# A change to a kernel

A Trainium2 kernel in raw Bass. Each change is traced through the code before it is run; then its result is given, and at the end why.

## The inputs

From the reference program:

~~~python
kernel_name = 'mk_flamingo_gated_d1_seqx_r8_8a1ce5'
~~~

The reference program's inputs, by name, type and shape:

~~~text
x: float32 [128, 64, 128]
ctx_1024: float32 [128, 64, 128]
g_xattn: float32 [1]
g_ffn: float32 [1]
L0_xattn_Wq: float32 [128, 128]
L0_xattn_Wk: float32 [128, 128]
L0_xattn_Wv: float32 [128, 128]
L0_xattn_Wp: float32 [128, 128]
L0_xattn_bp: float32 [128]
L0_ffn_gate_kernel: float32 [128, 8]
L0_ffn_w0_kernel: float32 [8, 128, 256]
L0_ffn_w1_kernel: float32 [8, 128, 256]
L0_ffn_wo_kernel: float32 [8, 256, 128]
~~~

## The kernel

This version passes the check below. Parts that the changes do not touch are left out, as marked.

~~~python
from contextlib import ExitStack
import concourse.bass as bass
from concourse import mybir
F32 = mybir.dt.float32
BF16 = mybir.dt.bfloat16
F32R = mybir.dt.float32r
U32 = mybir.dt.uint32
ALU = mybir.AluOpType
ACT = mybir.ActivationFunctionType
AX_X = mybir.AxisListType.X
P = 128
NB, S, D = 128, 64, 128
H, DH = 16, 8
NT = NB * S // P
PAIRS = H // 2
E, HID = 8, 256
ET = 2 * P
CAP = NT * P + ET
SPARE = E // 2
ZROWS = E * CAP + SPARE * ET
ROW = D + 2
EARLY = 3 * NT // 4
NFULL = 2 * EARLY * P // ET - (E - 1)
NET = (2 * NT + E - 1 + 1) // 2
NEARLY = (2 * EARLY + E - 1 + 1) // 2
PIECES = 2 * (NET - NFULL)
NTAB = NFULL + PIECES
SEG = 3 * E
NOWHERE = 2 * NT * P
EPS = 1e-5
SCALE = float(DH) ** -0.5
VW = 2 * (DH + 1)
VPAD = 64
VROW = (PAIRS - 1) * VW + VPAD
HALF = H // 2 * S
XW = D + E
class Tile:
    def __init__(self, unroll, turn, k):
        self.unroll, self.turn, self.k = unroll, turn, k
        self.val = k if turn is None else unroll * turn + k
    @property
    def lap(self):
        return self.k // self.unroll + (0 if self.turn is None else self.turn)
    def buf(self, n):
        return self.k % n
    def __add__(self, n):
        return Tile(self.unroll, self.turn, self.k + n)
class Pipeline:
    def __init__(self, tiles, behind, ahead, unroll, steady, turns):
        self.tiles, self.unroll, self.steady, self.turns = tiles, unroll, steady, turns
        self.first, self.last = -ahead, tiles - 1 + behind
    def at(self, step, off):
        turn, u = step
        if turn is None:
            return Tile(self.unroll, None, u + off) if 0 <= u + off < self.tiles else None
        return Tile(self.unroll, turn, self.steady + u + off)
    def run(self, eng, body, since=None, until=None):
        for t in range(self.first if since is None else since, self.steady):
            body((None, t))
        with eng.Fori(0, self.turns) as turn:
            for u in range(self.unroll):
                body((turn, u))
        for t in range(self.steady + self.unroll * self.turns, (self.last if until is None else until) + 1):
            body((None, t))
ATT_PE = Pipeline(NT, behind=2, ahead=5, unroll=8, steady=6, turns=5)
ATT_DVE = Pipeline(NT, behind=2, ahead=5, unroll=8, steady=7, turns=5)
ATT_ACT = Pipeline(NT, behind=6, ahead=1, unroll=8, steady=11, turns=5)
ATT_POOL = Pipeline(NT, behind=5, ahead=5, unroll=8, steady=10, turns=5)
EXPERTS = Pipeline(NET, behind=1, ahead=2, unroll=8, steady=18, turns=2)
SCATTERS = Pipeline(NET, behind=1, ahead=2, unroll=8, steady=26, turns=3)
CHUNK = 4
NCHUNK, CHUNKS_EARLY = NT // CHUNK, EARLY // CHUNK
COMBINE_AT = NET + 1 - CHUNKS_EARLY
def static(step, n):
    return step[0] is None and step[1] == n
def wait_for(eng, sem, t, back=0, per=1, part=None):
    v = per * (t.val - back) + (per if part is None else part + 1)
    if isinstance(v, int) and v <= 0:
        return
    eng.wait_ge(sem, v)
def wait_slot(eng, sems, t, per, back=0):
    n = len(sems)
    lap = t.k // n + (0 if t.turn is None else t.turn * (t.unroll // n))
    v = per * (lap + 1 - back // n)
    if isinstance(v, int) and v <= 0:
        return
    eng.wait_ge(sems[t.buf(n)], v)
def carry(eng):
    eng.nop(nofuse=True)
def flamingo_block(nc, A, out):
    with ExitStack() as ctx:
        def sb(name, shape, dt=F32):
            return ctx.enter_context(nc.sbuf_tensor(name, shape, dt))
        def ps(name, banks=1):
            return ctx.enter_context(nc.psum_tensor(name, [P, banks, 512] if banks > 1 else [P, 512], F32))
        def sem(name):
            return ctx.enter_context(nc.semaphore(name))
        xres = sb("xres", [P, NT, D])
        cring = sb("cring", [P, 4, D])
        xring = sb("xring", [P, 4, D])
        x1r = sb("x1r", [P, 4, XW])
        ident = sb("ident", [P, P])
        minus = sb("minus", [P, P], F32R)
        wnat = sb("wnat", [P, 4, D])
        wT = sb("wT", [P, 3, D])
        wTg = sb("wTg", [P, XW])
        idg = sb("idg", [P, XW])
        cosT = sb("cosT", [P, D])
        sinT = sb("sinT", [P, D])
        hmask = sb("hmask", [P, 4])
        gcol = sb("gcol", [P, 2])
        tg = sb("tg", [P, 2])
        bp = sb("bp", [P, D])
        bpc = sb("bpc", [P, 1])
        bpg = sb("bpg", [P, XW])
# ... lines 116 to 122 left out
        st1, st2 = sb("st1", [P, 2, 6]), sb("st2", [P, 2, 6])
# ... lines 124 to 140 left out
        zp = sb("zp", [P, 4, 2, ROW])
        top = sb("top", [P, 4, 8])
        idx = sb("idx", [P, 4, 8], U32)
# ... lines 144 to 151 left out
        before = sb("before", [P, 4, E], BF16)
# ... lines 153 to 161 left out
        psO = ps("psO")
# ... lines 163 to 166 left out
        minus_ready = sem("minus_ready")
        wT_ps, wT_sb, tanh_ready, bias_ready = sem("wT_ps"), sem("wT_sb"), sem("tanh_ready"), sem("bias_ready")
        logit_ps, logit_ready, bpc_in = sem("logit_ps"), sem("logit_ready"), sem("bpc_in")
        wp_in, turns_in, wp_ps = sem("wp_in"), sem("turns_in"), sem("wp_ps")
        st1_done, mv1_done, ve_done, rs_done, nm_done = sem("st1_done"), sem("mv1_done"), sem("ve_done"), sem("rs_done"), sem("nm_done")
        xc_ps, xc_sb = sem("xc_ps"), sem("xc_sb")
        q_ps, kv_ps, q_sb, rope_done = sem("q_ps"), sem("kv_ps"), sem("q_sb"), sem("rope_done")
        v9_done, kT_ps, k_sb = sem("v9_done"), sem("kT_ps"), sem("k_sb")
        s_ps, mx_done = [sem(f"s_ps{h}") for h in range(2)], [sem(f"mx_done{h}") for h in range(2)]
        shift_ps, exp_done = [sem(f"shift_ps{h}") for h in range(2)], [sem(f"exp_done{h}") for h in range(2)]
        p_ps, p_sb = [sem(f"p_ps{h}") for h in range(2)], [sem(f"p_sb{h}") for h in range(2)]
        pv_ps, rden_done, on_done = sem("pv_ps"), sem("rden_done"), sem("on_done")
        oT_ps, oT_sb, attn_ps, x1_done = sem("oT_ps"), sem("oT_sb"), sem("attn_ps"), sem("x1_done")
        st2_done, mv2_done, wq_step, gate_ps, gate_ready, wo_ready = sem("st2_done"), sem("mv2_done"), sem("wq_step"), sem("gate_ps"), sem("gate_ready"), sem("wo_ready")
        zn_done, lg_sb = sem("zn_done"), sem("lg_sb")
        kvr_done, top_done, idf_done = sem("kvr_done"), sem("top_done"), sem("idf_done")
        oh_done, gap_done, gaps_done, egap_done, chosen_done = sem("oh_done"), sem("gap_done"), sem("gaps_done"), sem("egap_done"), sem("chosen_done")
        before_done, place_ps = sem("before_done"), sem("place_ps")
        weight_done, place_done, hit_done, dest_done = sem("weight_done"), sem("place_done"), sem("hit_done"), sem("dest_done")
        tok_done, route_ready, pad_ready, spare_out = sem("tok_done"), sem("route_ready"), sem("pad_ready"), sem("spare_out")
        row_out = [sem(f"row_out{i}") for i in range(4)]
        x1_out = [sem(f"x1_out{i}") for i in range(2)]
        pad = sb("pad", [P, 2, ROW])
        cnt = sb("cnt", [P, E])
        ntu = sb("ntu", [P, 2, E], U32)
        early = sb("early", [P, 2, E], U32)
        ntf = sb("ntf", [P, E])
        ecnt = sb("ecnt", [P, E])
        ecu = sb("ecu", [P, 2, E], U32)
        ecf = sb("ecf", [P, E])
        seg_len = sb("seg_len", [P, SEG])
        seg_row = sb("seg_row", [P, SEG + 1])
        seg_step = sb("seg_step", [P, SEG])
        seg_end = sb("seg_end", [P, SEG])
# ... lines 201 to 233 left out
        def one(ap, t):
            return ap[:, t.val, :] if isinstance(t.val, int) else ap[:, bass.ds(t.val, 1), :].squeeze(1)
        def two(ap, t):
            return ap[:, t.val:t.val + 2, :] if isinstance(t.val, int) else ap[:, bass.ds(t.val, 2), :]
        def rows_in(eng, t):
            if t.turn is None and t.k == 0:
                eng.wait_ge(first_in, 32)
            else:
                wait_for(eng, tiles_in, t + (1 - t.buf(2)), per=16)
        def pad_list(eng, e):
            row = eng.value_load(padrow[0:1, e:e + 1], min_val=0, max_val=ZROWS - ET)
            eng.dma_start(lists[bass.ds(row, ET), :].rearrange("(p h) c -> p h c", h=2), pad[:, :, :]).then_inc(filled, 16)
        def late(t):
            return t.turn is None and t.k >= NFULL
        def entry(t, h):
            if late(t):
                k = NFULL + 2 * (t.k - NFULL) + h
                return slice(k, k + 1)
            return slice(t.val, t.val + 1) if isinstance(t.val, int) else bass.ds(t.val, 1)
        def rows_there(eng, t):
            if late(t):
                slot = range(t.buf(8), t.k + 1, 8)
                eng.wait_ge(z_in[t.buf(8)], sum(32 if n >= NFULL else 16 for n in slot))
            else:
                wait_slot(eng, z_in, t, 16)
        def expert(eng, t, h=0):
            return eng.value_load(table[0:1, 0, entry(t, h)], min_val=0, max_val=E - 1)
        yy = sb("yy", [P, 4, CHUNK, 2, D])
        y_in = [sem(f"y_in{i}") for i in range(4)]
        sum_done, total_done, out_done = sem("sum_done"), sem("total_done"), sem("out_done")
        EARLY_READY, LATE_READY = 11, 23
        r_d = results.rearrange("(c i p j) d -> p c i (j d)", j=2, i=CHUNK, p=P)
        xr_c = xres[:, :, :].rearrange("p (c i) d -> p c i d", i=CHUNK)
        o_c = o_d.rearrange("p (c i) d -> p c i d", i=CHUNK)
        with nc.Block() as block:
            @block.sync
            def _(sp):
                def scattered(t):
                    wait_for(sp, ve_done, t, back=-4)
                def load_ready(t):
                    wait_for(sp, tiles_in, t, back=1, per=16)
                    carry(sp)
                    wait_for(sp, xc_ps, t + 1, back=4)
                    wait_for(sp, st1_done, t + 1, back=4)
                def load(t):
                    carry(sp)
                    sp.dma_start(xring[:, t.buf(4):t.buf(4) + 2, :], two(x_d, t)).then_inc(tiles_in, 16)
                    sp.dma_start(cring[:, t.buf(4):t.buf(4) + 2, :], two(c_d, t)).then_inc(tiles_in, 16)
                def keep(t):
                    carry(sp)
                    sp.dma_start(two(xres, t), x1r[:, t.buf(4):t.buf(4) + 2, 0:D]).then_inc(x1_out[t.buf(4) // 2], 16)
                sp.dma_start(wnat[:, 0, :], A["L0_xattn_Wq"]).then_inc(wq_in, 16)
                sp.dma_start(xring[:, 0, :], x_d[:, 0, :]).then_inc(first_in, 16)
                sp.dma_start(cring[:, 0, :], c_d[:, 0, :]).then_inc(first_in, 16)
                sp.dma_start(cosT[:, :], A["rope_cos"]).then_inc(turns_in, 16)
                sp.dma_start(sinT[:, :], A["rope_sin"]).then_inc(turns_in, 16)
                sp.dma_start(xring[:, 1, :], x_d[:, 1, :]).then_inc(tiles_in, 16)
                sp.dma_start(cring[:, 1, :], c_d[:, 1, :]).then_inc(tiles_in, 16)
                sp.dma_start(hmask[:, :], A["head_mask"]).then_inc(tables_in, 16)
                sp.dma_start(gatew[:, :], A["L0_ffn_gate_kernel"]).then_inc(gate_in, 16)
                sp.dma_start(gcol[:, 0:1], A["g_xattn"].unsqueeze(0).broadcast_to([P, 1])).then_inc(gains_in, 16)
                sp.dma_start(gcol[:, 1:2], A["g_ffn"].unsqueeze(0).broadcast_to([P, 1])).then_inc(gains_in, 16)
                sp.dma_start(bp[:, :], A["L0_xattn_bp"].unsqueeze(0).broadcast_to([P, D])).then_inc(bpc_in, 16)
                sp.dma_start(bpc[:, :], A["L0_xattn_bp"].unsqueeze(1)).then_inc(bpc_in, 16)
                for t in range(2, 8, 2):
                    load_ready(Tile(4, None, t))
# ... lines 300 to 302 left out
                for e in range(E):
                    sp.dma_start(wo[:, e, :, :], A["L0_ffn_wo_kernel"][e].rearrange("(k h) d -> h k d", k=2)).then_inc(experts_in, 16)
                sp.wait_ge(e_const, 8)
                for n in range(SPARE):
                    sp.dma_start(lists[E * CAP + n * ET:E * CAP + (n + 1) * ET, :].rearrange("(p h) c -> p h c", h=2), pad[:, :, :]).then_inc(spare_out, 16)
                with sp.Fori(2, NT // 4) as turn:
                    for u in (0, 2):
                        wait_for(sp, x1_done, Tile(4, turn, u - 7))
                        carry(sp)
                        load_ready(Tile(4, turn, u))
                        scattered(Tile(4, turn, u - 7))
                        load(Tile(4, turn, u))
                        keep(Tile(4, turn, u - 8))
                def take(t):
                    rows = [sp.value_load(table[0:1, 1, entry(t, h)], min_val=0, max_val=ZROWS - (P if late(t) else ET))
                            for h in range(2 if late(t) else 1)]
                    wait_slot(sp, y_out, t, 32, back=8)
                    carry(sp)
                    if t.turn is not None or t.k >= 8:
                        wait_for(sp, y_sb, t, back=6)
                    carry(sp)
                    carry(sp)
                    if late(t):
                        for h in range(2):
                            sp.dma_start(zin[:, t.buf(8), h, :], lists[bass.ds(rows[h], P), :]).then_inc(z_in[t.buf(8)], 16)
                    else:
                        sp.dma_start(zin[:, t.buf(8), :, :], lists[bass.ds(rows[0], ET), :].rearrange("(p h) c -> p h c", h=2)).then_inc(z_in[t.buf(8)], 16)
                def fetch(k):
                    if k >= 4:
                        sp.wait_ge(total_done, k - 3)
                    sp.dma_start(yy[:, k % 4, :, :, :].rearrange("p i j d -> p i (j d)"), r_d[:, k, :, :]).then_inc(y_in[k % 4], 16)
                def results_out(tiles):
                    for i, n in enumerate(y_out):
                        sp.wait_ge(n, 32 * len(range(i, tiles, 8)))
                wait_for(sp, x1_done, Tile(4, None, NT - 7))
                scattered(Tile(4, None, NT - 7))
                keep(Tile(4, None, NT - 8))
                sp.wait_ge(early_table, EARLY_READY)
                for n in row_out:
                    sp.wait_ge(n, 32 * (EARLY // 4))
                for t in (0, 1):
                    take(Tile(8, None, t))
                for t in range(NT - 6, NT, 2):
                    for n in (t + 8 - NT, t + 9 - NT):
                        take(Tile(8, None, n))
                    wait_for(sp, x1_done, Tile(4, None, t + 1))
                    if t < NT - 2:
                        scattered(Tile(4, None, t + 1))
                    keep(Tile(4, None, t))
                for t in range(8, 16):
                    take(Tile(8, None, t))
                for e in range(E):
                    take(Tile(8, None, 16 + e))
                    if e == 0:
                        sp.wait_ge(late_table, 2)
                    pad_list(sp, e)
                with sp.Fori(3, NFULL // 8) as turn:
                    for u in range(8):
                        take(Tile(8, turn, u))
                for t in range(NFULL // 8 * 8, NFULL):
                    take(Tile(8, None, t))
# ... lines 364 to 379 left out
            def _(pe):
                def places(t, into):
                    wait_for(pe, chosen_done, t)
                    wait_for(pe, before_done, t, back=1)
                    wait_for(pe, place_done, t, back=4)
                    pe.matmul(into[:, 384:384 + 4 * E], lower[:, :], chosen[:, :, :], start=True, stop=False)
                    pe.matmul(into[:, 384:384 + 4 * E], allone[:, :], before[:, :, :], start=False, stop=True).then_inc(place_ps, 4)
                def count(into):
                    pe.matmul(into[:, 416:416 + E], allone[:, :], before[:, 0, :], start=True, stop=True).then_inc(count_ps, 1)
                def busy(n, into):
                    for _ in range(n):
                        pe.transpose(into, ident[:, :], ident[:, :])
                def inputs_turned(t):
                    rows_in(pe, t)
                    wait_for(pe, k_sb, t, back=3)
                    pe.transpose(psX[:, 0:P], xring[:, t.buf(4), :], ident[:, :])
                    pe.transpose(psX[:, P:2 * P], cring[:, t.buf(4), :], ident[:, :]).then_inc(xc_ps, 1)
                def keys_values(t):
                    wait_for(pe, xc_sb, t)
                    wait_for(pe, rope_done, t, back=1)
                    wait_for(pe, on_done, t, back=4)
                    pe.matmul(psK[:, 0:2 * D], xcT[:, t.buf(8), P:2 * P], wT[:, 1:3, :], start=True, stop=True).then_inc(kv_ps, 1)
                def queries(t):
                    wait_for(pe, xc_sb, t)
                    wait_for(pe, oT_sb, t, back=3)
                    pe.matmul(psO[:, 0:P], wT[:, 0, :], xcT[:, t.buf(8), 0:P], start=True, stop=True).then_inc(q_ps, 1)
                def attention_step(s):
                    def scores(t, h):
# ... lines 408 to 413 left out
                    def shift(h):
                        for g in (2 * h, 2 * h + 1):
                            last = pe.matmul(psH[h][:, g % 2, 0:256], minus[:, :],
                                             mx[:, 4 * g:4 * g + 4].unsqueeze(2).broadcast_to([P, 4, S]),
                                             start=False, stop=True, skip_group_check=True)
                        last.then_inc(shift_ps[h], 1)
                    def turn(t, h):
                        for n in range(4):
                            o = 256 + n % 2 * P
                            into = psG[:, n * P:(n + 1) * P] if h else psH[0][:, n // 2, o:o + P]
                            last = pe.transpose(into, ex[:, t.buf(2), h, n * P:(n + 1) * P], ident[:, :])
                        last.then_inc(p_ps[h], 1)
# ... lines 426 to 437 left out
                    if t := ATT_PE.at(s, 0):
                        if u := ATT_PE.at(s, 3):
                            wait_for(pe, q_sb, u)
                        wait_for(pe, oT_sb, t)
                        pe.matmul(psO[:, 368:368 + XW], xcT[:, t.buf(8), 0:P], idg[:, :], start=True, stop=False, skip_group_check=True)
                        pe.matmul(psO[:, 368:368 + XW], oT[:, t.buf(2), :], wTg[:, :], start=False, stop=True, skip_group_check=True).then_inc(attn_ps, 1)
                    if t := ATT_PE.at(s, 2):
                        wait_for(pe, mx_done[1], t)
# ... lines 446 to 453 left out
                    if static(s, -4):
# ... lines 455 to 457 left out
                        pe.matmul(psG[:, 2 * E:3 * E], wnat[:, 3, :], gatec[:, :], start=True, stop=True)
                        pe.matmul(psG[:, 3 * E:4 * E], bpc[:, 0:1].broadcast_to([P, P]), gatec[:, :], start=True, stop=True).then_inc(logit_ps, 1)
                        busy(2, psH[1][:, 1, 256:384])
                    if t := ATT_PE.at(s, 5):
# ... lines 462 to 510 left out
                def rows_turned(s):
                    if t := EXPERTS.at(s, 2):
                        rows_there(pe, t)
                        wait_for(pe, ez_sb, t, back=2)
                        for h in range(2):
                            last = pe.transpose(psZ[t.buf(2)][:, h * P:(h + 1) * P], zin[:, t.buf(8), h, 0:D], ident[:, :])
                        last.then_inc(ez_ps, 1)
# ... lines 518 to 592 left out
            @block.scalar
            def _(act):
                act.dma_start(wnat[:, 1, :], A["L0_xattn_Wk"]).then_inc(weights_in, 16)
                act.dma_start(wnat[:, 2, :], A["L0_xattn_Wv"]).then_inc(weights_in, 16)
                act.dma_start(wnat[:, 3, :], A["L0_xattn_Wp"]).then_inc(wp_in, 16)
                def half_gaps(t):
                    wait_for(act, gaps_done, t)
                    wait_for(act, weight_done, t, back=4)
                    nc.scalar.activation(egap[:, :], gaps[:, :], ACT.Tanh, scale=0.5).then_inc(egap_done, 4)
                def normalised(t):
                    wait_for(act, nm_done, t + (0 if t.buf(2) else 1))
                    wait_slot(act, row_out, t, 32, back=4)
                    nc.scalar.activation(zp[:, t.buf(4), :, 0:D], x1r[:, t.buf(4), 0:D].unsqueeze(1).broadcast_to([P, 2, D]), ACT.Identity,
                                         scale=rs[:, t.buf(4) // 2, 2 + t.buf(2):3 + t.buf(2)],
                                         bias=nmr[:, t.buf(4) // 2, t.buf(2):t.buf(2) + 1]).then_inc(zn_done, 1)
                def attention_step(s):
                    def exponentials(t, h):
                        nc.scalar.activation(ex[:, t.buf(2), h, :].rearrange("p (g c) -> p g c", g=2), psH[h][:, :, 0:256],
                                             ACT.Exp, scale=rs[:, t.buf(4) // 2, t.buf(2):t.buf(2) + 1]).then_inc(exp_done[h], 1)
                    def probabilities(t, h):
                        if h:
                            nc.scalar.copy(pT[:, t.buf(2), 1, :], psG[:, :]).then_inc(p_sb[1], 1)
                        else:
                            nc.scalar.copy(pT[:, t.buf(2), 0, :].rearrange("p (g c) -> p g c", g=2),
                                           psH[0][:, :, 256:512]).then_inc(p_sb[0], 1)
                    if t := ATT_ACT.at(s, 1):
                        wait_for(act, xc_ps, t)
                        wait_for(act, attn_ps, t, back=8)
                        nc.scalar.copy(xcT[:, t.buf(8), :], psX[:, 0:2 * P]).then_inc(xc_sb, 1)
                    if t := ATT_ACT.at(s, -2):
                        wait_for(act, shift_ps[0], t)
                        wait_for(act, p_ps[0], t, back=2)
                        wait_for(act, rs_done, t + (0 if t.buf(2) else 1))
                        exponentials(t, 0)
                    if t := ATT_ACT.at(s, -2):
                        wait_for(act, shift_ps[1], t)
                        wait_for(act, p_ps[1], t, back=2)
                        wait_for(act, rs_done, t + (0 if t.buf(2) else 1))
                        exponentials(t, 1)
                    if t := ATT_ACT.at(s, -3):
                        wait_for(act, oT_ps, t)
                        wait_for(act, attn_ps, t, back=2)
                        nc.scalar.copy(oT[:, t.buf(2), :], psO[:, P:2 * P]).then_inc(oT_sb, 1)
                    if (t := ATT_ACT.at(s, -6)) and t.buf(4) == 3:
                        half_gaps(t)
                    if t := ATT_ACT.at(s, -2):
                        wait_for(act, p_ps[0], t)
                        wait_for(act, pv_ps, t, back=2)
                        probabilities(t, 0)
                    if t := ATT_ACT.at(s, -2):
                        wait_for(act, p_ps[1], t)
                        wait_for(act, pv_ps, t, back=2)
                        probabilities(t, 1)
                    if t := ATT_ACT.at(s, 0):
                        wait_for(act, q_ps, t)
                        wait_for(act, s_ps[0], t, back=2)
                        nc.scalar.copy(qT[:, t.buf(2), :], psO[:, 0:P]).then_inc(q_sb, 1)
                    if t := ATT_ACT.at(s, -1):
                        wait_for(act, kvr_done, t)
                        wait_for(act, pv_ps, t, back=4)
                        for b in range(2):
                            for c in range(2):
                                src = kvr[b * S:(b + 1) * S, t.buf(2), D:2 * D] \
                                    .rearrange("p (n c w) -> p n c w", c=2, w=DH)[:, :, c, :]
                                dst = v9[c * S:(c + 1) * S, t.buf(4), b, 0:PAIRS * VW] \
                                    .rearrange("p (n c w) -> p n c w", c=2, w=DH + 1)[:, :, c, 0:DH]
                                last = nc.scalar.copy(dst, src)
                        last.then_inc(v9_done, 1)
                    if (t := ATT_ACT.at(s, -6)) and not (s[0] is None and s[1] >= NT + 2):
                        normalised(t)
                    if s[0] is None and EARLY + 3 <= s[1] < EARLY + 3 + E:
                        e = s[1] - (EARLY + 3)
                        if e == 0:
                            act.wait_ge(experts_in, 16 * (2 + E))
                        nc.scalar.activation(wo[:, e, :, :], wo[:, e, :, :], ACT.Copy, scale=tg[:, 1:2]).then_inc(wo_ready, 1)
                def weights(s):
                    if t := EXPERTS.at(s, 2):
                        e = [expert(act, t, h) for h in range(2 if late(t) else 1)]
                        wait_for(act, b_ps, t, back=2)
                        for h, n in enumerate(e):
                            last = nc.scalar.copy(wcur[:, t.buf(2), h, :, :], w01[:, bass.ds(n, 1), :, :].squeeze(1))
                        last.then_inc(w_done, 1)
                def silu(s):
                    if t := EXPERTS.at(s, 1):
                        wait_for(act, a_ps, t)
                        wait_for(act, h_done, t, back=2)
                        nc.scalar.activation(hs[:, t.buf(2), :], psA[t.buf(2)][:, :], ACT.Silu).then_inc(silu_done, 1)
# ... lines 680 to 687 left out
                def store(k):
                    act.wait_ge(total_done, k + 1)
                    act.dma_start(o_c[:, k, :, :], xr_c[:, k, :, :]).then_inc(out_done, 16)
                def experts_step(s):
                    if static(s, NFULL - 2):
# ... lines 693 to 729 left out
            def _(dve):
# ... lines 731 to 746 left out
                def gate():
                    dve.wait_ge(gate_ps, 1)
                    nc.vector.tensor_tensor(gatec[:, :], gatew[:, :], psG[:, 0:E], ALU.subtract).then_inc(gate_ready, 1)
                    nc.vector.tensor_copy(idg[:, 0:D], ident[:, :]).then_inc(logit_ready, 1)
                    dve.wait_ge(gate_ready, 1)
                    nc.vector.tensor_copy(idg[:, D:XW], gatec[:, :]).then_inc(logit_ready, 1)
# ... lines 753 to 789 left out
                def second_table(n):
                    if n == 0:
                        dve.wait_ge(count_ps, 2)
                        nc.vector.tensor_copy(cnt[:, :], psO[:, 416:416 + E]).then_inc(late_table, 1)
                        dve.wait_ge(late_table, 1)
                        nc.vector.tensor_tensor(padrow[:, :], cnt[:, :], base[:, :], ALU.add).then_inc(late_table, 1)
                        nc.vector.tensor_scalar(ntu[:, 0, :], cnt[:, :], float(P - 1), None, ALU.add).then_inc(late_table, 1)
                        nc.vector.tensor_scalar(ecu[:, 0, :], ecnt[:, :], float(P - 1), None, ALU.add).then_inc(late_table, 1)
                    if n == 1:
                        dve.wait_ge(late_table, 4)
# ... lines 800 to 805 left out
                    if n == 2:
# ... lines 807 to 809 left out
                        nc.vector.scalar_tensor_tensor(out=seg_row[:, E:2 * E], in0=seg_len[:, 0:E], scalar=float(P), in1=seg_row[:, 0:E],
                                                       op0=ALU.mult, op1=ALU.add).then_inc(late_table, 1)
                    if n == 3:
                        dve.wait_ge(late_table, 12)
                        nc.vector.scalar_tensor_tensor(out=seg_row[:, 2 * E:SEG], in0=seg_len[:, E:2 * E], scalar=float(P), in1=seg_row[:, E:2 * E],
                                                       op0=ALU.mult, op1=ALU.add).then_inc(late_table, 1)
                        nc.vector.tensor_tensor_scan(seg_end[:, :], seg_len[:, :], zeros[:, :], 0.0, ALU.add, ALU.add).then_inc(late_table, 1)
                        dve.wait_ge(late_table, 13)
                        nc.vector.tensor_tensor(seg_step[:, :], seg_row[:, 1:SEG + 1], seg_row[:, 0:SEG], ALU.subtract).then_inc(late_table, 1)
                        dve.wait_ge(late_table, 15)
                        nc.vector.scalar_tensor_tensor(out=jump[:, :], in0=seg_len[:, :], scalar=-float(P), in1=seg_step[:, :],
                                                       op0=ALU.mult, op1=ALU.add).then_inc(late_table, 1)
                    if n == 4:
                        dve.wait_ge(late_table, 16)
                        nc.vector.tensor_tensor(past[:, :, :], seg_end[:, :].unsqueeze(1).broadcast_to([P, PIECES, SEG]),
                                                tile_no[:, NFULL:NTAB].unsqueeze(2).broadcast_to([P, PIECES, SEG]), ALU.is_le).then_inc(late_table, 1)
                    if n == 5:
                        dve.wait_ge(late_table, 17)
# ... lines 828 to 831 left out
                    if n == 6:
                        dve.wait_ge(late_table, 19)
                        nc.vector.tensor_reduce(tfl[:, 0, NFULL:NTAB], hop[:, 0, :, :], AX_X, ALU.add).then_inc(late_table, 1)
                        nc.vector.tensor_reduce(tfl[:, 1, NFULL:NTAB], hop[:, 1, :, :], AX_X, ALU.add).then_inc(late_table, 1)
                    if n == 7:
                        dve.wait_ge(late_table, 21)
                        nc.vector.tensor_scalar(table[:, 0, NFULL:NTAB], tfl[:, 0, NFULL:NTAB], float(E - 1), None, ALU.min).then_inc(late_table, 1)
                        nc.vector.tensor_tensor(table[:, 1, NFULL:NTAB], tfl[:, 1, NFULL:NTAB], first_row[:, NFULL:NTAB], ALU.add).then_inc(late_table, 1)
                def rows(t, of):
                    wait_for(dve, place_ps, t)
                    nc.vector.tensor_tensor(place[:, :, :], of[:, 384:384 + 4 * E].rearrange("p (u e) -> p u e", u=4),
                                            base[:, :].unsqueeze(1).broadcast_to([P, 4, E]), ALU.add).then_inc(place_done, 4)
                def input_stats(t):
                    if t.turn is None and t.k == 1:
                        dve.wait_ge(first_in, 32)
                    rows_in(dve, t)
                    wait_for(dve, mv1_done, t, back=2)
                    for i in (1, 0):
                        carry(dve)
                        nc.vector.bn_stats(st1[:, 1 - i, :], xring[:, t.buf(4) - i, :]).then_inc(st1_done, 1)
                def means(t):
                    b = t.buf(4) // 2
                    wait_for(dve, rs_done, t, back=-4)
                    wait_for(dve, zn_done, t, back=4)
                    nc.vector.scalar_tensor_tensor(out=nmr[:, b, :], in0=mv[:, b, 2:4, 0], scalar=-1.0,
                                                   in1=rs[:, b, 2:4], op0=ALU.mult, op1=ALU.mult).then_inc(nm_done, 2)
                def hits(t):
                    wait_for(dve, place_done, t)
                    nc.vector.tensor_tensor(hit[:, :, :, :], oh[:, :, :, :],
                                            place[:, :, :].unsqueeze(2).broadcast_to([P, 4, 2, E]), ALU.mult).then_inc(hit_done, 4)
                def row_weights(t):
                    wait_for(dve, egap_done, t)
                    for i in (3, 2, 1, 0):
                        wait_slot(dve, row_out, t + -i, 32, back=4)
                    nc.vector.tensor_scalar(zp[:, :, 0, D + 1], egap[:, :], -0.5, 0.5, ALU.mult, ALU.add).then_inc(weight_done, 2)
                    nc.vector.tensor_scalar(zp[:, :, 1, D + 1], egap[:, :], 0.5, 0.5, ALU.mult, ALU.add).then_inc(weight_done, 2)
                def destinations(t):
                    wait_for(dve, hit_done, t)
                    with nc.allow_low_precision(reason="a row's number: whole and below 2**24"):
                        nc.vector.tensor_reduce(dest[:, :, :], hit[:, :, :, :], AX_X, ALU.add).then_inc(dest_done, 4)
                def attention_step(s):
                    def maxima(h):
                        nc.vector.tensor_reduce(mx[:, 8 * h:8 * h + 8].rearrange("p (g n) -> p g n", g=2),
                                                psH[h][:, :, 0:256].rearrange("p g (n k) -> p g n k", k=S),
                                                AX_X, ALU.max).then_inc(mx_done[h], 1)
                    if t := ATT_DVE.at(s, 1):
                        wait_for(dve, pv_ps, t)
                        wait_for(dve, oT_ps, t, back=2)
                        o = psK[:, 2 * D:2 * D + PAIRS * VW].rearrange("p (h w) -> p h w", w=DH + 1)
                        nc.vector.reciprocal(rden[:, :], o[:, :, DH]).then_inc(rden_done, 1)
                        wait_for(dve, rden_done, t)
                        nc.vector.tensor_tensor(on[:, t.buf(2), :].rearrange("p (h w) -> p h w", w=DH), o[:, :, 0:DH],
                                                rden[:, :].unsqueeze(2).broadcast_to([P, H, DH]), ALU.mult).then_inc(on_done, 1)
                    if (t := ATT_DVE.at(s, 4)) and t.buf(2):
                        wait_for(dve, st1_done, t)
                        wait_for(dve, rs_done, t, back=4)
                        for i in (1, 0):
                            carry(dve)
                            nc.vector.bn_aggr(mv[:, t.buf(4) // 2, 1 - i, :], st1[:, 1 - i, :]).then_inc(mv1_done, 1)
                    if (t := ATT_DVE.at(s, -1)) and t.buf(4) == 3:
                        wait_for(dve, idf_done, t)
                        nc.vector.tensor_tensor(oh[:, :, :, :], iot[:, :].unsqueeze(1).unsqueeze(1).broadcast_to([P, 4, 2, E]),
                                                idf[:, :, :].unsqueeze(3).broadcast_to([P, 4, 2, E]), ALU.is_equal).then_inc(oh_done, 4)
                    if t := ATT_DVE.at(s, 0):
                        wait_for(dve, attn_ps, t)
                        wait_for(dve, zn_done, t, back=4)
                        wait_slot(dve, [x1_out[i // 2] for i in range(4)], t, 16, back=4)
                        nc.vector.tensor_tensor(x1r[:, t.buf(4), :], psO[:, 368:368 + XW], bpg[:, :], ALU.add).then_inc(x1_done, 1)
                    if (t := ATT_DVE.at(s, 5)) and t.buf(2) and not static(s, -4):
                        input_stats(t)
                    if t := ATT_DVE.at(s, 3):
                        wait_for(dve, kT_ps, t)
                        wait_for(dve, s_ps[0], t, back=2)
                        nc.vector.tensor_tensor(kmask[:, t.buf(2), :, :], psX[:, 256:384].unsqueeze(1).broadcast_to([P, 4, D]),
                                                hmask[:, :].unsqueeze(2).broadcast_to([P, 4, D]), ALU.mult).then_inc(k_sb, 1)
                    if t := ATT_DVE.at(s, 0):
                        wait_for(dve, x1_done, t)
                        carry(dve)
                        nc.vector.bn_stats(st2[:, t.buf(2), :], x1r[:, t.buf(4), 0:D]).then_inc(st2_done, 1)
                        carry(dve)
                        nc.vector.max(top[:, t.buf(4), :], x1r[:, t.buf(4), D:XW]).then_inc(top_done, 1)
                    if t := ATT_DVE.at(s, 5):
                        wait_for(dve, kv_ps, t)
                        wait_for(dve, kvr_done, t, back=2)
                        swapped = psK[:, 0:2 * D].rearrange("p (a f o) -> p a f o", a=2, o=2)[:, :, :, ::-1]
                        sn = sinT[:, :].rearrange("p (f o) -> p f o", o=2).unsqueeze(1).broadcast_to([P, 2, D // 2, 2])
                        nc.vector.tensor_tensor(ropB[:, t.buf(2), :].rearrange("p (a f o) -> p a f o", a=2, o=2),
                                                swapped, sn, ALU.mult)
                    if t := ATT_DVE.at(s, 0):
                        wait_for(dve, st2_done, t)
                        carry(dve)
                        nc.vector.bn_aggr(mv[:, t.buf(4) // 2, 2 + t.buf(2), :], st2[:, t.buf(2), :]).then_inc(mv2_done, 1)
                    if (t := ATT_DVE.at(s, 0)) and t.buf(4) == 3:
                        wait_for(dve, top_done, t)
                        wait_for(dve, gaps_done, t, back=4)
                        nc.vector.tensor_tensor(gap[:, :], top[:, :, 1], top[:, :, 0], ALU.subtract).then_inc(gap_done, 4)
                    if (t := ATT_DVE.at(s, -2)) and t.buf(4) == 3:
                        rows(t, psX)
# ... lines 930 to 933 left out
                        cs = cosT[:, :].unsqueeze(1).broadcast_to([P, 2, D])
                        nc.vector.tensor_tensor(ropA[:, t.buf(2), :].rearrange("p (a f) -> p a f", a=2), kv, cs, ALU.mult).then_inc(rope_done, 1)
                    if (t := ATT_DVE.at(s, -2)) and t.buf(4) == 3:
                        hits(t)
                        row_weights(t)
                    if (t := ATT_DVE.at(s, -1)) and t.buf(2) and not static(s, NT):
                        means(t)
                    if (t := ATT_DVE.at(s, -2)) and t.buf(4) == 3:
                        destinations(t)
                    if t := ATT_DVE.at(s, 0):
                        wait_for(dve, top_done, t)
                        carry(dve)
                        nc.vector.max_index(idx[:, t.buf(4), :], top[:, t.buf(4), :], x1r[:, t.buf(4), D:XW]).then_inc(lg_sb, 1)
                    if (t := ATT_DVE.at(s, 0)) and t.buf(4) == 3:
                        wait_for(dve, lg_sb, t)
                        nc.vector.tensor_copy(idf[:, :, :], idx[:, :, 0:2]).then_inc(idf_done, 4)
                    if (t := ATT_DVE.at(s, -1)) and t.buf(4) == 3:
                        wait_for(dve, oh_done, t)
                        wait_for(dve, before_done, t, back=4)
                        nc.vector.tensor_tensor(chosen[:, :, :], oh[:, :, 0, :], oh[:, :, 1, :], ALU.add).then_inc(chosen_done, 4)
                    if t := ATT_DVE.at(s, 3):
                        wait_for(dve, s_ps[0], t)
                        wait_for(dve, shift_ps[0], t, back=1)
                        maxima(0)
                    if t := ATT_DVE.at(s, 3):
# ... lines 959 to 961 left out
                def inputs(s):
                    if t := EXPERTS.at(s, 2):
                        wait_for(dve, ez_ps, t)
                        wait_for(dve, b_ps, t, back=2)
                        nc.vector.tensor_copy(zT[:, t.buf(2), :], psZ[t.buf(2)][:, 0:ET]).then_inc(ez_sb, 1)
                def products(s):
                    if t := EXPERTS.at(s, 1):
                        wait_for(dve, b_ps, t)
                        wait_for(dve, silu_done, t)
                        wait_for(dve, y_ps, t, back=2)
                        nc.vector.tensor_tensor(hm[:, t.buf(2), :, :].rearrange("p k t -> p (k t)"), psB[t.buf(2)][:, :], hs[:, t.buf(2), :],
                                                ALU.mult).then_inc(h_done, 1)
                def combine(k):
                    dve.wait_ge(y_in[k % 4], 16 * (k // 4 + 1))
                    ya, yb = yy[:, k % 4, :, 0, :], yy[:, k % 4, :, 1, :]
                    nc.vector.tensor_tensor(ya, ya, yb, ALU.add).then_inc(sum_done, 1)
                    dve.wait_ge(sum_done, k + 1)
                    nc.vector.tensor_tensor(xr_c[:, k, :, :], xr_c[:, k, :, :], ya, ALU.add).then_inc(total_done, 1)
                def experts_step(s):
                    if s[0] is None:
                        second_table(s[1] - 7)
                    inputs(s)
                    products(s)
                    if s[0] is None and s[1] >= COMBINE_AT:
                        if s[1] == COMBINE_AT:
                            for n in x1_out:
                                dve.wait_ge(n, 16 * (NT // 4))
                        combine(s[1] - COMBINE_AT)
                input_stats(Tile(8, None, 1))
                gate()
                dve.wait_ge(turns_in, 16 * 2)
                attention_step((None, ATT_DVE.first))
                logits()
                attention_step((None, ATT_DVE.first + 1))
                dve.wait_ge(tables_in, 16)
                ATT_DVE.run(dve, attention_step, since=ATT_DVE.first + 2, until=NT - 3)
                inputs((None, -2))
                attention_step((None, NT - 2))
                inputs((None, -1))
# ... lines 1001 to 1017 left out
            def _(pool):
# ... lines 1019 to 1051 left out
                def scatter(t, rows):
# ... lines 1053 to 1055 left out
                    wait_for(pool, tok_done, end)
                    wait_for(pool, zn_done, t)
                    carry(pool)
                    for j in rows:
                        nc.gpsimd.indirect_dma_start(
                            lists, bass.IndirectOffsetOnAxis(ap=dest[:, t.buf(4), j:j + 1], axis=0),
                            zp[:, t.buf(4), j, :], None).then_inc(row_out[t.buf(4)], 16)
                def tokens(t):
                    src = tokid[:, t.val - 3:t.val + 1, :] if isinstance(t.val, int) else tokid[:, bass.ds(t.val - 3, 4), :]
                    for i in (3, 2, 1, 0):
                        wait_slot(pool, row_out, t + -i, 32, back=4)
                    carry(pool)
                    nc.gpsimd.tensor_copy(zp[:, :, :, D].bitcast(U32), src).then_inc(tok_done, 4)
                def counted(t):
                    wait_for(pool, place_ps, t)
                    wait_for(pool, before_done, t, back=1)
                    nc.gpsimd.tensor_tensor(before[:, 0, :], before[:, 3, :], chosen[:, 3, :], ALU.add).then_inc(before_done, 1)
                def powers(t, u):
                    if (t and t.buf(2)) or (u and not u.buf(2)):
# ... lines 1075 to 1079 left out
                        if t:
                            wait_for(pool, mv2_done, t)
                            wait_for(pool, zn_done, t, back=4)
                        nc.gpsimd.tensor_scalar(ve[:, b, r], mv[:, b, r, 1], EPS, None, ALU.add).then_inc(ve_done, 2)
                        wait_for(pool, ve_done, u + 1 if u else t, back=0 if u else -4)
                        nc.gpsimd.tensor_tensor(rs[:, b, r], ve[:, b, r], mhalf[:, r], ALU.pow).then_inc(rs_done, 2)
                def attention_step(s):
                    if t := ATT_POOL.at(s, 4):
                        wait_for(pool, rope_done, t)
                        wait_for(pool, kT_ps, t, back=2)
                        wait_for(pool, v9_done, t, back=2)
                        nc.gpsimd.tensor_tensor(kvr[:, t.buf(2), :], ropA[:, t.buf(2), :], ropB[:, t.buf(2), :],
                                                ALU.add).then_inc(kvr_done, 1)
                    if (t := ATT_POOL.at(s, -2)) and t.buf(4) == 3:
                        tokens(t)
                    if not static(s, NT - 1):
                        powers(ATT_POOL.at(s, 0), ATT_POOL.at(s, 3))
                    if (t := ATT_POOL.at(s, -2)) and t.buf(4) == 3:
                        counted(t)
                    if t := ATT_POOL.at(s, -5):
                        scatter(t, range(2))
                    if static(s, NT):
                        powers(ATT_POOL.at(s, -1), None)
                    if (t := ATT_POOL.at(s, -1)) and t.buf(4) == 3:
                        wait_for(pool, chosen_done, t)
                        for i in range(3):
                            wait_for(pool, before_done, t, back=4 - i)
                            nc.gpsimd.tensor_tensor(before[:, i + 1, :], before[:, i, :], chosen[:, i, :], ALU.add).then_inc(before_done, 1)
                    if (t := ATT_POOL.at(s, -1)) and t.buf(4) == 3:
                        wait_for(pool, gap_done, t)
                        wait_for(pool, egap_done, t, back=4)
                        wait_for(pool, rs_done, t, back=-4)
                        nc.gpsimd.tensor_tensor(gaps[:, :].rearrange("p (b i) -> p b i", b=2), gap[:, :].rearrange("p (b i) -> p b i", b=2),
                                                rs[:, :, 2:4], ALU.mult).then_inc(gaps_done, 4)
# ... lines 1114 to 1131 left out
_INS = ["x", "ctx_1024", "g_xattn", "g_ffn", "L0_xattn_Wq", "L0_xattn_Wk", "L0_xattn_Wv", "L0_xattn_Wp", "L0_xattn_bp",
        "L0_ffn_gate_kernel", "L0_ffn_w0_kernel", "L0_ffn_w1_kernel", "L0_ffn_wo_kernel"]
def shape_constants():
# ... lines 1135 to 1141 left out
    return {"rope_cos": np.tile(cos2, (P // S, 1)).astype(np.float32), "rope_sin": np.tile(sin2, (P // S, 1)).astype(np.float32),
            "head_mask": mask.astype(np.float32)}
def kernel(**inputs):
# ... lines 1145 to 1150 left out
    for name, a in [(n, inputs[n]) for n in _INS] + list(shape_constants().items()):
        a = _np.ascontiguousarray(a)
        arrays[f"in_{name}_dram"] = a
        args[name] = nc.dram_tensor(f"in_{name}_dram", a.shape, _mybir.dt.from_np(a.dtype), kind="ExternalInput").ap()
    args["lists"] = nc.dram_tensor("lists", (ZROWS, ROW), F32, kind="Internal").ap()
    args["results"] = nc.dram_tensor("results", (2 * NT * P, D), F32, kind="Internal").ap()
    out = nc.dram_tensor("out_0_dram", (NB, S, D), F32, kind="ExternalOutput").ap()
# ... lines 1158 to 1161 left out
~~~

## The check

Each version is built for the chip and then run in the instruction-level simulator with its race detector on. The run must end, and the outputs must be finite and agree with the reference within bounds. A version can fail by a data race, a semaphore race, a deadlock, NaN or inf, wrong values, a read of memory that it has not written, or a refusal by the build. The simulator fills memory that was never written with NaN and refuses most reads of bytes that still belong to an earlier tile.

## Change 1, to the kernel above

~~~diff
--- before.py
+++ after.py
@@ -95,10 +95,10 @@
             return ctx.enter_context(nc.psum_tensor(name, [P, banks, 512] if banks > 1 else [P, 512], F32))
         def sem(name):
             return ctx.enter_context(nc.semaphore(name))
-        xres = sb("xres", [P, NT, D])
+        x1 = sb("x1", [P, NT, D])
+        logit = sb("logit", [P, 4, XW - D])
         cring = sb("cring", [P, 4, D])
         xring = sb("xring", [P, 4, D])
-        x1r = sb("x1r", [P, 4, XW])
         ident = sb("ident", [P, P])
         minus = sb("minus", [P, P], F32R)
         wnat = sb("wnat", [P, 4, D])
@@ -176,7 +176,7 @@
         shift_ps, exp_done = [sem(f"shift_ps{h}") for h in range(2)], [sem(f"exp_done{h}") for h in range(2)]
         p_ps, p_sb = [sem(f"p_ps{h}") for h in range(2)], [sem(f"p_sb{h}") for h in range(2)]
         pv_ps, rden_done, on_done = sem("pv_ps"), sem("rden_done"), sem("on_done")
-        oT_ps, oT_sb, attn_ps, x1_done = sem("oT_ps"), sem("oT_sb"), sem("attn_ps"), sem("x1_done")
+        oT_ps, oT_sb, attn_ps, x1_done, logit_done = sem("oT_ps"), sem("oT_sb"), sem("attn_ps"), sem("x1_done"), sem("logit_done")
         st2_done, mv2_done, wq_step, gate_ps, gate_ready, wo_ready = sem("st2_done"), sem("mv2_done"), sem("wq_step"), sem("gate_ps"), sem("gate_ready"), sem("wo_ready")
         zn_done, lg_sb = sem("zn_done"), sem("lg_sb")
         kvr_done, top_done, idf_done = sem("kvr_done"), sem("top_done"), sem("idf_done")
@@ -185,7 +185,6 @@
         weight_done, place_done, hit_done, dest_done = sem("weight_done"), sem("place_done"), sem("hit_done"), sem("dest_done")
         tok_done, route_ready, pad_ready, spare_out = sem("tok_done"), sem("route_ready"), sem("pad_ready"), sem("spare_out")
         row_out = [sem(f"row_out{i}") for i in range(4)]
-        x1_out = [sem(f"x1_out{i}") for i in range(2)]
         pad = sb("pad", [P, 2, ROW])
         cnt = sb("cnt", [P, E])
         ntu = sb("ntu", [P, 2, E], U32)
@@ -263,7 +262,7 @@
         sum_done, total_done, out_done = sem("sum_done"), sem("total_done"), sem("out_done")
         EARLY_READY, LATE_READY = 11, 23
         r_d = results.rearrange("(c i p j) d -> p c i (j d)", j=2, i=CHUNK, p=P)
-        xr_c = xres[:, :, :].rearrange("p (c i) d -> p c i d", i=CHUNK)
+        xr_c = x1[:, :, :].rearrange("p (c i) d -> p c i d", i=CHUNK)
         o_c = o_d.rearrange("p (c i) d -> p c i d", i=CHUNK)
         with nc.Block() as block:
             @block.sync
@@ -279,9 +278,6 @@
                     carry(sp)
                     sp.dma_start(xring[:, t.buf(4):t.buf(4) + 2, :], two(x_d, t)).then_inc(tiles_in, 16)
                     sp.dma_start(cring[:, t.buf(4):t.buf(4) + 2, :], two(c_d, t)).then_inc(tiles_in, 16)
-                def keep(t):
-                    carry(sp)
-                    sp.dma_start(two(xres, t), x1r[:, t.buf(4):t.buf(4) + 2, 0:D]).then_inc(x1_out[t.buf(4) // 2], 16)
                 sp.dma_start(wnat[:, 0, :], A["L0_xattn_Wq"]).then_inc(wq_in, 16)
                 sp.dma_start(xring[:, 0, :], x_d[:, 0, :]).then_inc(first_in, 16)
                 sp.dma_start(cring[:, 0, :], c_d[:, 0, :]).then_inc(first_in, 16)
@@ -312,7 +308,6 @@
                         load_ready(Tile(4, turn, u))
                         scattered(Tile(4, turn, u - 7))
                         load(Tile(4, turn, u))
-                        keep(Tile(4, turn, u - 8))
                 def take(t):
                     rows = [sp.value_load(table[0:1, 1, entry(t, h)], min_val=0, max_val=ZROWS - (P if late(t) else ET))
                             for h in range(2 if late(t) else 1)]
@@ -336,7 +331,6 @@
                         sp.wait_ge(n, 32 * len(range(i, tiles, 8)))
                 wait_for(sp, x1_done, Tile(4, None, NT - 7))
                 scattered(Tile(4, None, NT - 7))
-                keep(Tile(4, None, NT - 8))
                 sp.wait_ge(early_table, EARLY_READY)
                 for n in row_out:
                     sp.wait_ge(n, 32 * (EARLY // 4))
@@ -348,7 +342,6 @@
                     wait_for(sp, x1_done, Tile(4, None, t + 1))
                     if t < NT - 2:
                         scattered(Tile(4, None, t + 1))
-                    keep(Tile(4, None, t))
                 for t in range(8, 16):
                     take(Tile(8, None, t))
                 for e in range(E):
@@ -602,7 +595,7 @@
                 def normalised(t):
                     wait_for(act, nm_done, t + (0 if t.buf(2) else 1))
                     wait_slot(act, row_out, t, 32, back=4)
-                    nc.scalar.activation(zp[:, t.buf(4), :, 0:D], x1r[:, t.buf(4), 0:D].unsqueeze(1).broadcast_to([P, 2, D]), ACT.Identity,
+                    nc.scalar.activation(zp[:, t.buf(4), :, 0:D], one(x1, t).unsqueeze(1).broadcast_to([P, 2, D]), ACT.Identity,
                                          scale=rs[:, t.buf(4) // 2, 2 + t.buf(2):3 + t.buf(2)],
                                          bias=nmr[:, t.buf(4) // 2, t.buf(2):t.buf(2) + 1]).then_inc(zn_done, 1)
                 def attention_step(s):
@@ -894,9 +887,8 @@
                                                 idf[:, :, :].unsqueeze(3).broadcast_to([P, 4, 2, E]), ALU.is_equal).then_inc(oh_done, 4)
                     if t := ATT_DVE.at(s, 0):
                         wait_for(dve, attn_ps, t)
-                        wait_for(dve, zn_done, t, back=4)
-                        wait_slot(dve, [x1_out[i // 2] for i in range(4)], t, 16, back=4)
-                        nc.vector.tensor_tensor(x1r[:, t.buf(4), :], psO[:, 368:368 + XW], bpg[:, :], ALU.add).then_inc(x1_done, 1)
+                        nc.vector.tensor_tensor(logit[:, t.buf(4), :], psO[:, 368 + D:368 + XW], bpg[:, D:XW], ALU.add).then_inc(logit_done, 1)
+                        nc.vector.tensor_tensor(one(x1, t), psO[:, 368:368 + D], bpg[:, 0:D], ALU.add).then_inc(x1_done, 1)
                     if (t := ATT_DVE.at(s, 5)) and t.buf(2) and not static(s, -4):
                         input_stats(t)
                     if t := ATT_DVE.at(s, 3):
@@ -907,9 +899,10 @@
                     if t := ATT_DVE.at(s, 0):
                         wait_for(dve, x1_done, t)
                         carry(dve)
-                        nc.vector.bn_stats(st2[:, t.buf(2), :], x1r[:, t.buf(4), 0:D]).then_inc(st2_done, 1)
+                        nc.vector.bn_stats(st2[:, t.buf(2), :], one(x1, t)).then_inc(st2_done, 1)
+                        wait_for(dve, logit_done, t)
                         carry(dve)
-                        nc.vector.max(top[:, t.buf(4), :], x1r[:, t.buf(4), D:XW]).then_inc(top_done, 1)
+                        nc.vector.max(top[:, t.buf(4), :], logit[:, t.buf(4), :]).then_inc(top_done, 1)
                     if t := ATT_DVE.at(s, 5):
                         wait_for(dve, kv_ps, t)
                         wait_for(dve, kvr_done, t, back=2)
@@ -943,7 +936,7 @@
                     if t := ATT_DVE.at(s, 0):
                         wait_for(dve, top_done, t)
                         carry(dve)
-                        nc.vector.max_index(idx[:, t.buf(4), :], top[:, t.buf(4), :], x1r[:, t.buf(4), D:XW]).then_inc(lg_sb, 1)
+                        nc.vector.max_index(idx[:, t.buf(4), :], top[:, t.buf(4), :], logit[:, t.buf(4), :]).then_inc(lg_sb, 1)
                     if (t := ATT_DVE.at(s, 0)) and t.buf(4) == 3:
                         wait_for(dve, lg_sb, t)
                         nc.vector.tensor_copy(idf[:, :, :], idx[:, :, 0:2]).then_inc(idf_done, 4)
@@ -984,8 +977,7 @@
                     products(s)
                     if s[0] is None and s[1] >= COMBINE_AT:
                         if s[1] == COMBINE_AT:
-                            for n in x1_out:
-                                dve.wait_ge(n, 16 * (NT // 4))
+                            dve.wait_ge(x1_done, NT)
                         combine(s[1] - COMBINE_AT)
                 input_stats(Tile(8, None, 1))
                 gate()
~~~

### Trace

1. The diff, hunk by hunk.
 - Allocation: `xres` becomes `x1` [P,64,128]; `x1r` [P,4,136] goes; `logit` [P,4,8] is added.
 - Semaphores: `logit_done` added, two `x1_out` removed.
 - `xr_c` is a view of `x1`.
 - SP: `keep` and its three kinds of call go.
 - ACT `normalised`: reads `one(x1, t)`.
 - DVE add: split in two (bank psO, columns 368+128..503, then 368..495); waits on `zn_done` and `x1_out` removed.
 - DVE `bn_stats`, `max`, `max_index`: read `x1` or `logit`; one `logit_done` wait added.
 - DVE combine: waits `x1_done` 64 in place of `x1_out`.

2. Space and names. `x1` has the 32768 bytes per partition of `xres`. `x1r` gave back 4*136*4 = 2176 and `logit` takes 128, so usage falls by 2048. Semaphores fall by one. Every printed use of `x1r`, `xres`, `x1_out` and `keep` is replaced. `logits` is a separate function, and its body is left out.

3. Operands. `logit[:, b, :]` has 8 elements, the same width as `x1r[:, b, D:XW]`, so `max` and `max_index` see the same shape. Each add has one PSUM input (psO) and one SBUF input (`bpg`), with fp32 output to SBUF. Sizes are 8 and 128, and column 368+136 = 504 stays within the 512-column bank.

4. Dynamic index. DVE has `unroll=8, steady=7, turns=5`. Steps -5..6 are static, the loop covers 7..46, and 47 onward is static. At step (turn 2, u 3), `at(s,0)` gives k=10, val = 16+10 = 26, buf(4) = 2; 26 mod 4 = 2, so the slot and the full index name one tile. `one` handles both int and register values. The last tile, 63, is static and inside 64. For ACT, steady=11 at offset -6 gives k=5+u; turn 4, u 7 gives 32+12 = 44, in range. Do a register wait and a register address clash on one instruction? The x1 add has no wait directly before it, since `attn_ps` goes to the static logit add. `bn_stats` has a `carry`. On ACT, `weights` already pairs a register wait with `bass.ds` on one copy, so `normalised` takes a form present in the kernel.

5. Removed `zn_done, t, back=4`, first role: it kept DVE from overwriting x1r slot t%4 before ACT read t-4. `x1[t]` is written once by the add, so tile 4 goes to row 4 and tile 0 stays. `logit` slot 0 at tile 4 was read by `max` and `max_index` of tile 0, both on DVE four steps earlier. DVE is strict FIFO and has since passed waits on its own later increments (`x1_done` for tiles 1..3), which implies those reads are finished.

6. Second role of that wait: does it shield `mv`? `bn_aggr` of tile 4 writes `mv[:, 0, 2, :]`, and Pool reads `mv[:, b, r, 1]` for tiles 0,1 in `powers`. Counting `rs_done`: the pairs u=0 and u=2 give 4, then t=1 with u=4 gives 6. DVE `means(1)` runs at step 2 and waits `rs_done` >= 1+4+1 = 6, after Pool's read. `bn_aggr(4)` comes at step 4. For tiles 6 and 7, `means(3)` at step 4 waits for 8, before steps 6 and 7. In the middle, tile 28: `means(25)` at step 26 waits 30, which covers pair 24,25. The remaining reader, `means` itself on DVE, precedes the `x1_done` wait of step 4. So `mv` is still ordered.

7. Other slots that might lean on it. `nmr`: `means` keeps its own `zn_done` back=4; at t=5 that is >= 2, tiles 0 and 1 read. `rs`: Pool `powers` waits `zn_done` back=4 itself. `zp` column D+1 and `dest`: `row_weights` waits all four `row_out` slots, and `destinations` follows on the same engine. `top` and `idx`: read by DVE only in the printed lines. `gap`: `gaps_done` back=4. `chosen`: `before_done` back=4 for Pool, with `place_ps` in `rows` for PE. Each but `top` and `idx` has its own wait.

8. Removed `x1_out` wait. It guarded x1r against the DMA of `keep`; that DMA no longer exists. SP still loads `xring` after `xc_ps` and `st1_done` back=4, which are the readers of the input ring. `load` keeps its `carry`. SP still waits `x1_done` and `ve_done`, whose counts are unchanged. Removing waits adds no cycle.

9. New reads after write. `bn_stats(x1[t])` follows `wait_for(dve, x1_done, t)`, value t+1, and one increment per tile. `max` follows `logit_done` t+1, incremented once per tile; `max_index` follows `top_done`, later still. ACT reads `x1[t]` after `nm_done`, whose chain is `x1_done`, `st2_done`, `mv2_done`, `ve_done`/`rs_done`, `means`. For tile 0 it waits for the pair, value 2. Both cross-engine and same-engine visibility are covered.

10. psO bank. The Trainium skill's PSUM page says any two engines on one bank and quadrant collide, so two DVE reads widen the exposed window. Before attention output t, PE waits `q_sb` of t+3 and `oT_sb` of t, so those ACT reads are finished. Could PE's next write slip between the two adds? PE needs a DVE signal made after the add; no printed PE line waits on `x1_done`. Both adds sit where the single one sat, with no other DVE increment between them except `logit_done`, on which only DVE waits. Any DVE increment that released PE after the old add follows both now. Some PE waits of `attention_step` are left out.

11. In-place combine. `combine(k)` writes `x1` rows 4k..4k+3 from step NET+1-12 = 57. The earlier readers are DVE `bn_stats` and ACT `normalised`. `products` has waited `silu_done` for tiles well into the expert phase, and ACT, strict FIFO, issues those SiLUs after its early normalisations; the late ones also precede, since ACT issues them before the SiLUs of the late expert tiles. `dve.wait_ge(x1_done, NT)` needs 64 and gets 64. The out store waits `total_done` k+1 as before. The values match: x1 used to be copied to `xres` unchanged.

12. Weighing. No fault remains in the printed lines. The riskiest new access is the `mv` write without the `zn_done` wait, closed by `wait_for(dve, rs_done, t, back=-4)` in `means` two steps earlier. The next is the split psO read, closed by DVE order. The forecast is a pass, with the residual doubt on left-out PE lines and the builder's handling of register addresses on DVE.

Verdict before the run: it passes the check (chance of passing: 88 in 100).

### Result

The version passed the check. It also gave the right result on a Trainium2 chip.

## Why change 1 passed

A near version failed with a data race:

~~~text
RaceCondition: Single-core race (core 0)
READ(x1) without proper synchronization with prior op WRITE(x1) which is DVE instruction #48, but this READ is only synchronized with DVE instructions through #47.
Prior Instruction I-10545 : DVE TensorTensor out=[dt.float32@x1_set:[[8192, 128], [1, 128]]] in=[dt.float32@psO_set+368:[[512, 128], [1, 128]], dt.float32@bpg_set:[[136, 128], [1, 128]]] op=AluOpType.add  update:S[x1_done]++1
Current Instruction I-10557 : DVE BNStats out=[dt.float32@st2_set:[[12, 128], [1, 6]]] in=[dt.float32@x1_set:[[8192, 128], [1, 128]]]  update:S[st2_done]++1
~~~

From that version to this one:

~~~diff
--- before.py
+++ after.py
@@ -898,7 +898,8 @@
                                                 hmask[:, :].unsqueeze(2).broadcast_to([P, 4, D]), ALU.mult).then_inc(k_sb, 1)
                     if t := ATT_DVE.at(s, 0):
-                        wait_for(dve, logit_done, t)
+                        wait_for(dve, x1_done, t)
                         carry(dve)
                         nc.vector.bn_stats(st2[:, t.buf(2), :], one(x1, t)).then_inc(st2_done, 1)
+                        wait_for(dve, logit_done, t)
                         carry(dve)
                         nc.vector.max(top[:, t.buf(4), :], logit[:, t.buf(4), :]).then_inc(top_done, 1)
~~~

The place where this most easily breaks is the split add. Tile t now has two DVE writes in order: `logit[:, t.buf(4), :]` with `logit_done`, then `one(x1, t)` with `x1_done`. A wait on the first semaphore says nothing about the second write. This version puts `wait_for(dve, x1_done, t)` before `bn_stats` reads `one(x1, t)`, and `wait_for(dve, logit_done, t)` before `max` reads `logit`. Each semaphore gains one per tile and each wait asks for t+1, so each read waits for its own producer.

The near version had only `wait_for(dve, logit_done, t)` before `bn_stats`. Its message names the pair: I-10545, the add from `psO_set+368` that updates `x1_done`, and I-10557, BNStats reading `x1_set`. The read is synchronized through DVE #47 while the write is #48; #47 is likely the logit add issued just before.

The deciding rule comes from the message and from the Trainium skill's VectorE page: issue order and the DRAIN do not make a same-engine read after a write safe. The page adds that one intervening DVE op removed the stale read it measured; the near version on a chip is not run.

The dropped slot waits guarded the four-slot `x1r`; `x1` has one row per tile.

The trace in hindsight. The forecast was right. Step 9 decided it: it pairs `bn_stats(x1[t])` with `x1_done` at t+1 and `max` with `logit_done` at t+1, the distinction the near version loses. Step 12 ranked the `mv` write as riskiest, while the near run fails at the read that step 9 had closed. Step 10 rested partly on left-out PE lines of `attention_step`. Step 11 took the order of ACT's late normalisations against its SiLUs from lines that are left out. The simulator pass settles for the simulator the doubts of step 12 about left-out PE lines and about register addresses on DVE; the right result on the chip shows the build is accepted and works there.

To carry over. When one instruction that wrote a combined tile is split into two writes with separate semaphores, check that every reader, on the same engine too, waits on the semaphore of the write that produced its bytes or on a later increment that implies it (on the same engine an explicit drain between the write and the read serves too), above all where the other semaphore belongs to the earlier write.
